# A change to a kernel

A Trainium2 kernel in raw Bass. Each change is traced through the code before it is run; then its result is given, and at the end why.

## The inputs

The reference program's inputs, by name, type and shape:

~~~text
x: float32 [16, 512, 128]
adj: float32 [512, 512]
L0_gnn_Wg0: float32 [128, 128]
L0_gnn_bg0: float32 [128]
L0_gnn_Wg1: float32 [128, 128]
L0_gnn_bg1: float32 [128]
L0_gnn_Wih: float32 [4, 512, 128]
L0_gnn_Whh: float32 [4, 512, 128]
L0_gnn_bih: float32 [4, 512]
L0_gnn_bhh: float32 [4, 512]
L1_gnn_alpha_train: float32 [512]
L1_gnn_w: float32 [128, 128]
L1_gnn_d: float32 [128]
L1_gnn_fc_in_w: float32 [128, 128]
L1_gnn_fc_in_b: float32 [128]
L2_gnn_W1: float32 [128, 128]
L2_gnn_b1: float32 [128]
L2_gnn_W2: float32 [128, 128]
L2_gnn_b2: float32 [128]
L3_gnn_W_lin: float32 [128, 128]
L3_gnn_W_val: float32 [128, 128]
L3_gnn_a: float32 [4, 32]
L3_gnn_W_out: float32 [128, 128]
L3_gnn_src: int32 [256]
L3_gnn_dst: int32 [256]
~~~

## The kernel

This version passes the check below. Parts that the changes do not touch are left out, as marked.

~~~python
from contextlib import ExitStack
import concourse.bass as bass
from concourse import mybir
F32 = mybir.dt.float32
I32 = mybir.dt.int32
ALU = mybir.AluOpType
ACT = mybir.ActivationFunctionType
AX = mybir.AxisListType
ds = bass.ds
P = 128
N = 512
C = N // P
B = 16
D = 128
TINY = 1e-30
HOUSE = N - 2
class Link:
    def __init__(self, eng, sem, lag=0):
        self.eng, self.sem, self.lag, self.n = eng, sem, lag, 0
# ... lines 20 to 27 left out
    def wait(self, back=0):
        self.eng.wait_ge(self.sem, self.n - back)
    def flush(self):
        self.eng.wait_ge(self.sem, self.n)
# ... lines 32 to 35 left out
    def restart(self):
        self.eng.sem_clear(self.sem)
        self.n = 0
def magnitude(dve, out, x):
    return dve.scalar_tensor_tensor(out=out, in0=x, scalar=-1.0, in1=x, op0=ALU.mult, op1=ALU.max)
def take(eng, sem, n=1):
    eng.wait_ge(sem, n)
    eng.sem_inc(sem, -n)
def allocators(nc, ctx):
    def sb(name, shape, dt=F32):
        return ctx.enter_context(nc.sbuf_tensor(name, shape, dt))
    def ps(name, shape, dt=F32):
        return ctx.enter_context(nc.psum_tensor(name, shape, dt))
    def sem(name):
        return ctx.enter_context(nc.semaphore(name))
    return sb, ps, sem
def laplacian(nc, k, adj, x):
    with ExitStack() as ctx:
        sb, ps, sem = allocators(nc, ctx)
        sums = sb("sums", [P, 8, C])
        dsel = sb("dsel", [P, C, P])
        dinv_row = ps("dinv_row", [P, N])
        turned = ps("turned", [P, 2, N])
# ... lines 59 to 100 left out
        def _(act):
            act.wait_ge(deg_ready, 1)
            act.activation(sums[:, 5, :], sums[:, 4, :], ACT.Sqrt).then_inc(root_ready, 1)
        @block.vector
        def _(dve):
# ... lines 106 to 113 left out
            for c in range(C):
                dve.wait_ge(turn_ready, c + 1)
                dve.tensor_copy(k.adj_t[:, c, :], turned[:, c % 2, :]).then_inc(turn_used, 1)
# ... lines 117 to 131 left out
            for c in range(C):
                dve.tensor_scalar(dsel[:, c, :], k.ident[:], inv[:, c:c + 1], None, ALU.mult).then_inc(diag_ready, 1)
# ... lines 134 to 140 left out
            for c in range(C):
                here = k.neg[:, c, c * P:(c + 1) * P]
# ... lines 143 to 146 left out
def tridiagonal(nc, k):
    with ExitStack() as ctx:
        sb, ps, sem = allocators(nc, ctx)
# ... lines 150 to 155 left out
        first = sb("first", [P, C, N])
# ... lines 157 to 226 left out
        def _(dve):
# ... lines 228 to 260 left out
            dve.nop().then_inc(opened, 1)
# ... lines 262 to 273 left out
            def step(j, row, c0, last):
                n = C - c0
                here, there = j % 2, 1 - j % 2
# ... lines 277 to 386 left out
            for p, base, steps, c0 in panels:
# ... lines 388 to 398 left out
                dve.nop().then_inc(opened, 1)
# ... lines 400 to 409 left out
            mark(dve.tensor_scalar(first[:, 0, P:2 * P], k.ident[:], A[:, C - 1, N - 2:N - 1], None, ALU.mult), "last")
            after("last")
            dve.nop().then_inc(set_up, 1)
# ... lines 413 to 418 left out
        def _(pe):
            def norm(j, c0):
                n = C - c0
                if n >= 3:
                    pe.matmul(norm_of(n), k.ones[:], xx_sum[:], start=True, stop=True).then_inc(norm_ready, 1)
# ... lines 424 to 452 left out
            for p, base, steps, c0 in panels:
                n = C - c0
                for j in range(steps):
# ... lines 456 to 483 left out
                    if n > 1:
                        pe.wait_ge(dve_did, pos["pp", row])
                        pe.matmul(totals[:, 0:2], k.ones[:], pp_sum[:], start=True, stop=True).then_inc(dot_ready, 1)
# ... lines 487 to 505 left out
            pe.matmul(change[:, 1, 0:P], k.ones[:], first[:, 0, P:2 * P], start=True, stop=True).then_inc(set_up, 1)
        @block.scalar
        def _(act):
            def casts(p, c0, where):
# ... lines 510 to 512 left out
                for r in range(c0, C):
                    if p:
                        act.wait_ge(dve_did, pos["changed", p, r])
                    act.copy(parts[:, 0, r, o:N], A[:, r, o:N]).then_inc(cast_ready, 1)
                for r in range(c0, C):
                    act.wait_ge(dve_did, pos["rest", p, r])
                    act.copy(parts[:, 1, r, o:N], rest[:, r, o:N]).then_inc(cast_ready, 1)
            act.wait_ge(set_up, 5)
            act.wait_ge(opened, 1)
            for p, base, steps, c0 in panels:
                n = C - c0
                casts(p, c0, None)
                for j in range(steps):
                    row = base + j
                    if j == 0:
                        if n == 1:
                            act.wait_ge(dve_did, pos["changed", p, C - 1])
                        act.copy(prod_e[:, c0:C, 0], A[:, c0:C, row + 1]).then_inc(column_ready, 1)
                    act.wait_ge(norm_ready, row + 1)
                    act.activation(root[:], norm_of(n)[:, 0:1], ACT.Sqrt, bias=tiny[:]).then_inc(root_ready, 1)
                    act.copy(vwv[:, c0:C, 1 - j % 2, 2], first[:, c0:C, row + 1]).then_inc(e_ready, 1)
                    act.wait_ge(dve_did, pos["tau", row])
                    act.activation(vwv[:, c0:C, 2 + j, 0:3:2], v[:, c0:C].unsqueeze(2).broadcast_to([P, n, 2]), ACT.Copy,
# ... lines 536 to 538 left out
                    if j + 1 < steps:
                        act.wait_ge(dve_did, pos["ae", row])
                        act.copy(prod_e[:, c0:C, 0], A[:, c0:C, row + 2]).then_inc(column_ready, 1)
                act.wait_ge(turned_ready, p + 1)
                act.copy(wv_t[0:4 * steps, c0 * P:N], change[0:4 * steps, 1, c0 * P:N]).then_inc(sides_ready, 1)
                act.activation(k.off[:, base:base + steps], off_panel[:, 0:steps], ACT.Copy, scale=-1.0)
                act.copy(k.tau[:, base:base + steps], tau_panel[:, 0:steps])
                act.copy(k.refl[:, c0:C, base:base + steps], vwv[:, c0:C, 2:2 + steps, 0])
# ... lines 547 to 550 left out
BLOCK = 8
SPLITS = (N // 32, N // 16, N // 8, N // 4, N // 2)
def eigenvalues(nc, k):
    L = C * CUTS
# ... lines 555 to 557 left out
    with ExitStack() as ctx:
        sb, ps, sem = allocators(nc, ctx)
# ... lines 560 to 582 left out
        moved = sb("moved", [P, C])
# ... lines 584 to 602 left out
        def _(act):
            act.nop().then_inc(poly_free, 2)
            with act.Fori(0, (1 + ROUNDS) * H // BLOCK // 2) as _:
                for b in range(2):
                    take(act, poly_full)
                    take(act, sign_free)
                    act.activation(sign[:, b], poly[:, b, :, 1:BLOCK + 2, :], ACT.Sign).then_inc(sign_full, 1)
                    act.drain().then_inc(poly_free, 1)
                    take(act, both_full)
                    take(act, agree_free)
                    act.activation(agree[:], both[:, :, 0:BLOCK * L], ACT.Abs).then_inc(agree_full, 1)
        @block.tensor
        def _(pe):
            pe.nop().then_inc(sign_free, 2)
            pe.nop().then_inc(agree_free, 1)
            pe.wait_ge(set_up, 2)
            def rows_of(b, way, s):
                return sign[:, b, way, s:s + BLOCK, :].rearrange("p s l -> p (s l)")
            def sweep():
                take(pe, total_clear)
                pe.matmul(total[:], identb[:], zero[:], start=True, stop=True, skip_group_check=True)
                with pe.Fori(0, H // BLOCK // 2) as _:
                    for b in range(2):
                        take(pe, sign_full)
                        for way in range(2):
                            here = both[:, way, 0:BLOCK * L]
                            pe.matmul(here, identb[:], rows_of(b, way, 0), start=True, stop=False)
                            last = pe.matmul(here, identb[:], rows_of(b, way, 1), start=False, stop=True)
                        last.then_inc(both_full, 1)
                        take(pe, agree_full)
                        pe.nop().then_inc(sign_free, 1)
                        for way in range(2):
                            last = pe.matmul(total[:], identb[:], agree[:, way, :], start=False, stop=True,
                                             skip_group_check=True)
# ... lines 637 to 639 left out
            take(pe, passed_ready)
            for g in range(C):
                for h in range(2):
                    last = pe.matmul(all_passed[:, g:g + 1], passed[:, h, g * P:(g + 1) * P], k.ones[:, 0:1],
                                     start=(h == 0), stop=(h == 1))
            last.then_inc(all_passed_ready, 1)
            with pe.Fori(0, ROUNDS) as _:
                sweep()
        @block.vector
        def _(dve):
            link = Link(dve, dve_link)
            dve.memset(zero[:], 0.0).then_inc(set_up, 1)
            dve.tensor_copy(identb[:], k.ident[:]).then_inc(set_up, 1)
# ... lines 653 to 655 left out
            for way, src in ((0, k.off[:, 0:H - 1]), (1, k.off[:, H:N - 1][:, ::-1])):
                link(dve.scalar_tensor_tensor(out=off2[:, way, 1:H], in0=src, scalar=-1.0, in1=src,
# ... lines 658 to 674 left out
            dve.nop().then_inc(total_clear, 1)
            take(dve, poly_free)
            link.restart()
            pair = Link(dve, dve_link, lag=1)
            def sweep():
                link(dve.memset(poly[:, 0, :, 0, :], 0.0))
                link(dve.memset(poly[:, 0, :, 1, :], 1.0))
                link.restart()
                for i in range(H // BLOCK // 4):
                    for turn in range(4):
                        b = turn % 2
                        for s in range(BLOCK):
                            row = i * (4 * BLOCK) + (turn * BLOCK + s)
                            last = s == BLOCK - 1
                            for way in range(2):
                                pair(dve.scalar_tensor_tensor(out=term[:, way, :], in0=flat, scalar=rows[:, way, row:row + 1],
                                                              in1=poly[:, b, way, s + 1, :], op0=ALU.subtract, op1=ALU.mult))
                            if last:
                                pair(dve.tensor_scalar(size2[:], poly[:, b, :, s:s + 2, :].bitcast(I32), EXPONENT, None,
                                                       ALU.bitwise_and))
                            for way in range(2):
                                pair(dve.scalar_tensor_tensor(out=poly[:, b, way, s + 2, :], in0=poly[:, b, way, s, :],
                                                              scalar=off2[:, way, row:row + 1], in1=term[:, way, :],
                                                              op0=ALU.mult, op1=ALU.subtract))
                                if last and way == 0:
                                    pair(dve.tensor_tensor(size[:], size2[:, :, 0, :], size2[:, :, 1, :], ALU.max))
                                elif last:
                                    pair(dve.tensor_scalar(size[:], size[:], -1.0, float(TOP), ALU.mult, ALU.add))
                        pair.flush()
                        dve.nop().then_inc(poly_full, 1)
                        newest = poly[:, b, :, BLOCK:BLOCK + 2, :]
                        take(dve, poly_free)
                        pair.now(dve.tensor_tensor(poly[:, 1 - b, :, 0:2, :], newest,
                                                   size[:].bitcast(F32).unsqueeze(2).broadcast_to([P, 2, 2, L]), ALU.mult))
                    pair.restart()
                p0, p1, r0, r1 = (poly[:, 0, way, s, :] for way in range(2) for s in range(2))
# ... lines 711 to 722 left out
                take(dve, total_ready)
                link(dve.tensor_reduce(count[:], total[:].rearrange("p (s l) -> p l s", l=L), AX.X, ALU.add))
                dve.nop().then_inc(total_clear, 1)
# ... lines 726 to 728 left out
            link.restart()
            for l in range(L):
                pair(dve.scalar_tensor_tensor(out=passed[:, l % 2, :], in0=need_row[:], scalar=count[:, l:l + 1],
                                              in1=passed[:, l % 2, :], op0=ALU.is_le, op1=ALU.add))
            pair.flush()
            dve.nop().then_inc(passed_ready, 1)
            take(dve, all_passed_ready)
            pair.now(dve.scalar_tensor_tensor(out=k.lam[:], in0=all_passed[:], scalar=width[:], in1=k.lam[:],
                                              op0=ALU.mult, op1=ALU.add))
            pair.restart()
            with dve.Fori(0, ROUNDS) as _:
                link(dve.tensor_scalar(width[:], width[:], 1.0 / (CUTS + 1), None, ALU.mult))
                link(dve.tensor_scalar(steps[:], k.iota[:, 1:CUTS + 1], width[:], None, ALU.mult))
                link(dve.tensor_tensor(cut[:], steps[:].unsqueeze(1).broadcast_to([P, C, CUTS]),
                                       k.lam[:].unsqueeze(2).broadcast_to([P, C, CUTS]), ALU.add))
                link.restart()
                sweep()
                link(dve.tensor_tensor(fewer[:], count[:].rearrange("p (g j) -> p g j", g=C),
                                       need[:].unsqueeze(2).broadcast_to([P, C, CUTS]), ALU.is_ge))
                link(dve.tensor_reduce(moved[:], fewer[:], AX.X, ALU.add))
                link(dve.scalar_tensor_tensor(out=k.lam[:], in0=moved[:], scalar=width[:], in1=k.lam[:],
                                              op0=ALU.mult, op1=ALU.add))
                link.restart()
            link(dve.tensor_scalar(width[:], width[:], 0.5, None, ALU.mult))
            link(dve.tensor_scalar(k.lam[:], k.lam[:], width[:], None, ALU.add))
STEPS = 8
def diffusion_terms(nc, k):
    dt = 1.0 / STEPS
    from math import comb
    with ExitStack() as ctx:
        sb, ps, sem = allocators(nc, ctx)
        half = sb("half", [P, N])
# ... lines 761 to 763 left out
        power = sb("power", [P, STEPS + 1, D])
        pi = sb("pi", [P, STEPS + 1, D])
        dcol = sb("dcol", [P, 1])
        S, q, M = k.S, k.M, k.M
        bank = ps("diff_ps", [P, 8, N])
# ... lines 769 to 774 left out
        def _(dve):
            link = Link(dve, dve_link)
            dve.wait_ge(sig, 1)
            link(dve.tensor_scalar(half[:], half[:], 0.5 * dt, None, ALU.mult))
            link(dve.tensor_tensor(S[:], k.adj_t[:], half[:].unsqueeze(1).broadcast_to([P, C, N]), ALU.mult))
            link(dve.tensor_scalar(keep[:], half[:], -1.0, 1.0 - dt, ALU.mult, ALU.add))
            for c in range(C):
                here = slice(c * P, (c + 1) * P)
                link(dve.tensor_tensor(keep[:, here], keep[:, here], k.ident[:], ALU.mult))
                link(dve.tensor_tensor(S[:, c, here], S[:, c, here], keep[:, here], ALU.add))
            link(dve.tensor_scalar(dcol[:], k.cols[:, 34:35], 0.0, 1.0, ALU.max, ALU.min))
            link(dve.tensor_scalar(scaled[:], k.sq_t[:, 0, :], dcol[:], dt, ALU.mult, ALU.mult))
            link(dve.tensor_copy(power[:, 0, :], k.ident[:]))
            ready.append(link.n)
            dve.wait_ge(pe_done, 1)
            link(dve.tensor_copy(W[:], bank[:, 0, 0:D]))
            link(dve.tensor_copy(power[:, 1, :], W[:]))
            ready.append(link.n)
            for j in range(2, STEPS + 1):
                dve.wait_ge(pe_done, j)
                link(dve.tensor_copy(power[:, j, :], bank[:, j % 2, 0:D]))
                ready.append(link.n)
            for i in range(STEPS + 1):
                link(dve.tensor_scalar(pi[:, i, :], power[:, STEPS - i, :], float(comb(STEPS, i)), None, ALU.mult))
            link(dve.memset(q[:], 0.0))
            for n in range(STEPS):
                for i in range(STEPS - n):
                    link(dve.scalar_tensor_tensor(out=q[:, i, :], in0=power[:, n, :], scalar=dt * comb(n + i, i),
                                                  in1=q[:, i, :], op0=ALU.mult, op1=ALU.add))
            ready.append(link.n)
            dve.wait_ge(pe_done, STEPS + 1)
            for i in range(STEPS + 1):
                link(dve.tensor_tensor(M[:, i, :], bank[:, 2 + i // 4, (i % 4) * D:(i % 4 + 1) * D], q[:, i, :], ALU.add))
                link(dve.tensor_copy(k.r[:, i, :], bank[0:1, 5 + i // 4, (i % 4) * D:(i % 4 + 1) * D]))
            link(dve.tensor_tensor(M[:, 0, :], M[:, 0, :], k.ident[:], ALU.add))
        @block.scalar
        def _(act):
            act.activation(half[:], k.alpha[:], ACT.Sigmoid).then_inc(sig, 1)
        @block.tensor
        def _(pe):
            pe.wait_ge(dve_link, ready[1])
            pe.matmul(bank[:, 0, 0:D], k.sq_t[:, 0, :], scaled[:], start=True, stop=True).then_inc(pe_done, 1)
            for j in range(2, STEPS + 1):
                pe.wait_ge(dve_link, ready[j])
                pe.matmul(bank[:, j % 2, 0:D], W[:], power[:, j - 1, :], start=True, stop=True).then_inc(pe_done, 1)
            pe.wait_ge(dve_link, ready[STEPS + 2])
            for i in range(STEPS + 1):
                pe.matmul(bank[:, 2 + i // 4, (i % 4) * D:(i % 4 + 1) * D], k.w[:, 4, :], pi[:, i, :], start=True, stop=True)
                last = pe.matmul(bank[0:1, 5 + i // 4, (i % 4) * D:(i % 4 + 1) * D], k.cols[:, 33:34], pi[:, i, :],
                                 start=True, stop=True)
            last.then_inc(pe_done, 1)
# ... lines 826 to 839 stand in the diff
        norm = sb("norm", [P, C])
        root = sb("vroot", [P, C])
        s = sb("s", [P, 24, C])
        one = sb("one", [P, 16])
        root_ready = sem("vroot_ready")
        norm_ready = sem("norm_ready")
        top_ready = sem("top_ready")
        tops_ready = sem("tops_ready")
        dve_link = sem("vec_dve_link")
        block = ctx.enter_context(nc.Block())
        @block.gpsimd
# ... lines 851 to 929 stand in the diff
            link(dve.tensor_tensor(piv[:, :, 0, :], k.diag[:].unsqueeze(2).broadcast_to([P, N, C]), lam_all, ALU.subtract))
# ... lines 931 to 950 stand in the diff
            offs = k.off[:].unsqueeze(1).broadcast_to([P, C, N])
            link(dve.tensor_tensor(gam[:], top, bottom, ALU.add))
            link(dve.tensor_tensor(gam[:], gam[:], diag, ALU.subtract))
            for g in range(C):
                link(dve.tensor_scalar(gam[:, g, :], gam[:, g, :], k.lam[:, g:g + 1], None, ALU.add))
            link(magnitude(dve, gam[:], gam[:]))
            link(dve.tensor_reduce(low[:], gam[:], AX.X, ALU.min))
            link(dve.tensor_scalar(k.work[:], k.iota[:], 1.0, None, ALU.add))
            for g in range(C):
                link(dve.scalar_tensor_tensor(out=mask[:, g, :], in0=gam[:, g, :], scalar=low[:, g:g + 1], in1=k.work[:],
                                              op0=ALU.is_le, op1=ALU.mult))
            link(dve.tensor_reduce(low[:], mask[:], AX.X, ALU.max))
            for g in range(C):
                link(dve.tensor_scalar(mask[:, g, :], mask[:, g, :], low[:, g:g + 1], None, ALU.is_equal))
            both = piv[:].rearrange("p k t g -> p (k t g)")
            link(dve.tensor_scalar(gam[:].rearrange("p g k -> p (g k)"), both[:, 0:C * N], 0.0, TINY, ALU.is_equal, ALU.mult))
            link(dve.tensor_tensor(both[:, 0:C * N], both[:, 0:C * N], gam[:].rearrange("p g k -> p (g k)"), ALU.add))
            link(dve.tensor_scalar(gam[:].rearrange("p g k -> p (g k)"), both[:, C * N:], 0.0, TINY, ALU.is_equal, ALU.mult))
            link(dve.tensor_tensor(both[:, C * N:], both[:, C * N:], gam[:].rearrange("p g k -> p (g k)"), ALU.add))
            link(dve.reciprocal(both, both))
            up, down = top, bottom
            link(dve.scalar_tensor_tensor(out=up, in0=top, scalar=-1.0, in1=offs, op0=ALU.mult, op1=ALU.mult))
            link(dve.memset(down[:, :, 0:1], 0.0))
            link(dve.scalar_tensor_tensor(out=down[:, :, 1:N], in0=bottom[:, :, 1:N], scalar=-1.0,
                                          in1=k.off[:, 0:N - 1].unsqueeze(1).broadcast_to([P, C, N - 1]),
                                          op0=ALU.mult, op1=ALU.mult))
            for g in range(C):
                link(dve.tensor_tensor_scan(gam[:, g, ::-1], up[:, g, ::-1], mask[:, g, ::-1], 0.0, ALU.mult, ALU.add))
                link(dve.tensor_tensor_scan(k.vec[:, g, :], down[:, g, :], mask[:, g, :], 0.0, ALU.mult, ALU.add))
            link(dve.tensor_tensor(k.vec[:], k.vec[:], gam[:], ALU.add))
            link(dve.tensor_tensor(k.vec[:], k.vec[:], mask[:], ALU.subtract))
            link(dve.tensor_tensor(gam[:], k.vec[:], k.vec[:], ALU.mult))
# ... lines 983 to 985 left out
            link(dve.reciprocal(norm[:], root[:]))
# ... lines 987 to 990 left out
            def join(m, c):
# ... lines 992 to 994 left out
                link(dve.tensor_tensor(a, k.vec[:, :, m - 1], norm[:], ALU.mult))
                link(dve.tensor_tensor(b, k.vec[:, :, m], norm[:], ALU.mult))
# ... lines 997 to 1002 left out
            signs(sign, k.vec[:, :, 0])
# ... lines 1004 to 1034 left out
            for g in range(C):
                link(dve.tensor_scalar(k.vec[:, g, :], k.vec[:, g, :], sign[:, g:g + 1], None, ALU.mult))
def back_transform(nc, k):
    LEVELS = 7
    with ExitStack() as ctx:
        sb, ps, sem = allocators(nc, ctx)
# ... lines 1041 to 1055 left out
        def _(pool):
            pool.affine_select(out=upper[:], in_=k.ones[:], compare_op=ALU.is_gt, fill=0.0, base=0,
                               pattern=[[1, P]], channel_multiplier=-1).then_inc(consts, 1)
        @block.tensor
        def _(pe):
            turn = [0]
            def mine(last):
                turn[0] += 1
                last.then_inc(pe_done, 1)
                pe.wait_ge(dve_done, turn[0])
            for c in range(C):
                for g in range(C):
                    last = pe.transpose(area[:, c, g * P:(g + 1) * P], k.vec[:, g, c * P:(c + 1) * P], k.ident[:])
# ... lines 1069 to 1074 left out
            for b in range(C):
                last = pe.transpose(area[:, b, 0:P], pw[:, 1, b, :], k.ident[:])
# ... lines 1077 to 1086 left out
            for b in range(C):
                for c in range(C):
                    last = pe.transpose(area[:, b, c * P:(c + 1) * P], k.refl[:, c, b * P:(b + 1) * P], k.ident[:])
# ... lines 1090 to 1099 left out
            for i in range(C):
                for c in range(C):
                    last = pe.transpose(area[:, i, c * P:(c + 1) * P], k.u[:, c, i * P:(i + 1) * P], k.ident[:])
            mine(last)
        @block.vector
        def _(dve):
            turn = [0]
            def theirs():
                turn[0] += 1
                dve.wait_ge(pe_done, turn[0])
# ... lines 1110 to 1112 left out
            for c in range(C):
                chain(dve.tensor_tensor(junk[:, c, :], k.tau[:, c * P:(c + 1) * P], k.ident[:], ALU.mult))
# ... lines 1115 to 1127 left out
            for b in range(C):
                chain(dve.tensor_tensor(inv[:, b, :], pw[:, 0, b, :], k.ident[:], ALU.add))
# ... lines 1130 to 1153 left out
            chain(dve.tensor_copy(k.u_t[:], area[:]))
            done()
def load(nc, k, ins):
    with ExitStack() as ctx:
        sb, ps, sem = allocators(nc, ctx)
# ... lines 1159 to 1161 left out
        square = sb("square", [P, 4, D])
        area = ps("load_area", [P, 4, N])
        loaded = sem("weights_loaded")
        turned = sem("weights_turned")
        used = sem("load_area_used")
        pool_link = sem("load_pool_link")
        vec = sem("vectors_loaded")
# ... lines 1169 to 1173 left out
        def _(act):
            def get(to, name, view):
                act.dma_start(to, view(ins[name])).then_inc(loaded, 16)
            get(wih[:], "L0_gnn_Wih", lambda w: w.rearrange("s (g r) d -> r (s g) d", r=P))
            get(whh[:], "L0_gnn_Whh", lambda w: w.rearrange("s (g r) d -> r (s g) d", r=P))
            for i, name in enumerate(("L1_gnn_w", "L3_gnn_W_lin", "L3_gnn_W_val", "L3_gnn_W_out")):
                get(square[:, i, :], name, lambda w: w)
            for i, name in enumerate(("L0_gnn_Wg0", "L0_gnn_Wg1", "L2_gnn_W1", "L2_gnn_W2", "L1_gnn_fc_in_w")):
# ... lines 1182 to 1184 left out
        def _(pool):
            pool.dma_start(stack[0:16, :], ins["L0_gnn_bih"].rearrange("s (g r) -> (s g) r", r=P)).then_inc(vec, 16)
            pool.dma_start(stack[16:32, :], ins["L0_gnn_bhh"].rearrange("s (g r) -> (s g) r", r=P)).then_inc(vec, 16)
            for i, name in enumerate(("L2_gnn_b1", "L1_gnn_fc_in_b", "L1_gnn_d")):
                pool.dma_start(stack[32 + i:33 + i, :], ins[name].rearrange("(o r) -> o r", o=1)).then_inc(vec, 16)
            pool.dma_start(stack[35:36, :], ins["L3_gnn_a"].rearrange("(o h) j -> o (h j)", o=1)).then_inc(vec, 16)
            for i, name in enumerate(("L0_gnn_bg0", "L0_gnn_bg1", "L2_gnn_b2")):
                pool.dma_start(k.rows[:, i, :], ins[name].rearrange("(o r) -> o r", o=1)).then_inc(vec, 16)
            pool.dma_start(k.alpha[:], ins["L1_gnn_alpha_train"].rearrange("(o n) -> o n", o=1)
                           .broadcast_to([P, N])).then_inc(vec, 16)
            for i, name in enumerate(("L3_gnn_src", "L3_gnn_dst")):
                pool.dma_start(k.edge_row[:, i, :], ins[name].rearrange("(o e) -> o e", o=1)
                               .broadcast_to([P, E])).then_inc(vec, 16)
            pool.wait_ge(vec, 16 * 12)
            pool.nop().then_inc(pool_link, 1)
        @block.tensor
        def _(pe):
            pe.wait_ge(loaded, 16 * 11)
            pe.wait_ge(pool_link, 1)
            for j, src in enumerate((wih, whh)):
                if j:
                    pe.wait_ge(used, 1)
                for s in range(4):
                    for g in range(4):
                        last = pe.transpose(area[:, s, g * P:(g + 1) * P], src[:, s * 4 + g, :], k.ident[:])
                last.then_inc(turned, 1)
            pe.wait_ge(used, 2)
            for i in range(4):
                pe.transpose(area[:, 0, i * P:(i + 1) * P], square[:, i, :], k.ident[:])
            pe.transpose(area[:, 1, 0:36], stack[0:36, :], k.ident[0:36, 0:36]).then_inc(turned, 1)
        @block.vector
        def _(dve):
            for j, to in enumerate((k.wih_t, k.whh_t)):
                dve.wait_ge(turned, j + 1)
                dve.tensor_copy(to[:], area[:].rearrange("p s (g r) -> p (s g) r", r=P)).then_inc(used, 1)
            dve.wait_ge(turned, 3)
# ... lines 1221 to 1225 left out
def graph_conv(nc, k):
    with ExitStack() as ctx:
        sb, ps, sem = allocators(nc, ctx)
# ... lines 1229 to 1231 left out
        bias = sb("gc_bias", [P, D])
        rowsum = sb("rowsum", [1, N])
        bank = [ps(f"gc{i}", [P, 2, N]) for i in range(4)]
# ... lines 1235 to 1239 left out
        def _(pe):
            pe.matmul(bank[3][:, 0, 0:D], k.ones[0:1, :], k.rows[0:1, 1, :], start=True, stop=True)
            for c in range(C):
                last = pe.matmul(bank[3][0:1, 1, :], k.ones[:, 0:1], k.adj_t[:, c, :], start=(c == 0), stop=(c == C - 1))
# ... lines 1244 to 1278 left out
        def _(dve):
            dve.wait_ge(ready[3], 1)
            dve.tensor_copy(bias[:], bank[3][:, 0, 0:D]).then_inc(bias_ready, 1)
# ... lines 1282 to 1284 left out
            for i in range(B + 2):
# ... lines 1286 to 1291 left out
                if 0 <= b:
# ... lines 1293 to 1295 left out
                    dve.tensor_tensor(mixed[:, b % 2, :, :], bank[2][:, b % 2, :].rearrange("p (c d) -> p c d", d=D),
                                      bias[:].unsqueeze(1).broadcast_to([P, C, D]), ALU.add).then_inc(done[2], 1)
# ... lines 1298 to 1310 left out
def lstms(nc, k):
    with ExitStack() as ctx:
        sb, ps, sem = allocators(nc, ctx)
# ... lines 1314 to 1318 left out
        bank = ps("gate_ps", [P, 2, 4, N])
# ... lines 1320 to 1332 left out
        def _(pe):
            for s, nb, nw in plan:
# ... lines 1335 to 1353 left out
                for slot in range(2):
                    take(pe, state_ready[slot])
                    pe.nop().then_inc(state_ready[slot], 1)
        @block.scalar
        def _(act):
            for slot in range(2):
                act.nop().then_inc(gates_read[slot], 1)
            for s, nb, nw in plan:
                w = (s - 1) * 4
                n = nb * nw
                with act.Fori(0, B // nb // 2) as _:
                    for t in range(s):
                        for slot in range(2):
                            take(act, gates_ready[slot])
                            gates = [g for g in range(4) if t or g != 1]
                            for g in gates:
                                last = act.activation(gate[:, slot, g, 0:n], bank[:, slot, g, 0:n], FUNCS[g],
                                                      bias=k.gate_bias[:, w + g:w + g + 1])
# ... lines 1372 to 1379 left out
        def _(dve):
            link = Link(dve, dve_link)
            for slot in range(2):
                dve.nop().then_inc(state_ready[slot], 1)
# ... lines 1384 to 1409 left out
        _, ps, sem = allocators(nc, ctx)
        bank = ps("turn_back", [P, 4, N])
# ... lines 1412 to 1429 left out
def layer_norm(nc, k, tag, out=None):
    R = C * B
    with ExitStack() as ctx:
        sb, _, sem = allocators(nc, ctx)
# ... lines 1434 to 1436 left out
        sq = sb("sq" + tag, [P, C, B, D])
# ... lines 1438 to 1445 left out
        def _(act):
            for c in range(C):
                act.wait_ge(centred, c + 1)
                act.activation(sq[:, c], k.x[:, c], ACT.Square).then_inc(squared, 1)
# ... lines 1450 to 1452 left out
        def _(dve):
            link = Link(dve, dve_link)
            per = lambda t, c: t[:, c * B:(c + 1) * B]
# ... lines 1456 to 1476 left out
def turn_x(nc, k):
    with ExitStack() as ctx:
        _, ps, sem = allocators(nc, ctx)
        bank = ps("turn_x", [P, 4, N])
# ... lines 1481 to 1498 left out
        def _(act):
            for b in range(1, B, 2):
                act.wait_ge(ready, b + 1)
                act.copy(k.h[:, b, :], bank[:, b % 4, :]).then_inc(used_act, 1)
def spectral(nc, k):
    with ExitStack() as ctx:
        sb, ps, sem = allocators(nc, ctx)
# ... lines 1506 to 1508 left out
        bias = sb("sp_bias", [P, D])
        bank = [ps(f"sp{i}", [P, 2, N]) for i in range(4)]
# ... lines 1511 to 1516 left out
        def _(pe):
            pe.matmul(bank[3][:, 0, 0:D], k.ones[0:1, :], k.rows[0:1, 2, :], start=True, stop=True).then_inc(bias_sent, 1)
# ... lines 1519 to 1542 left out
            for j in range(16):
                g, nt = j // C, j % C
# ... lines 1545 to 1553 left out
        def _(dve):
            dve.wait_ge(bias_sent, 1)
            dve.tensor_copy(bias[:], bank[3][:, 0, 0:D]).then_inc(bias_ready, 1)
            dve.wait_ge(bias_ready, 1)
            for i in range(B + 2):
# ... lines 1559 to 1564 left out
                if 0 <= b:
                    dve.wait_ge(ready[2], b + 1)
                    dve.tensor_tensor(res[:, :, b, :], bank[2][:, b % 2, :].rearrange("p (c d) -> p c d", d=D),
                                      bias[:].unsqueeze(1).broadcast_to([P, C, D]), ALU.add).then_inc(done[2], 1)
            for j in range(16):
                g, nt = j // C, j % C
                dve.wait_ge(ready[3], j + 1)
                to = k.x[:, nt, g * 4:g * 4 + 4, :]
# ... lines 1573 to 1582 left out
E = 256
HEADS = 4
EC = E // P
def attention(nc, k):
    DH = D // HEADS
    with ExitStack() as ctx:
        sb, ps, sem = allocators(nc, ctx)
# ... lines 1590 to 1602 left out
        pair = sb("pair", [P, 2, 2, E])
# ... lines 1604 to 1625 left out
        def _(pe):
            turn = [0]
            def theirs():
                turn[0] += 1
                pe.wait_ge(dve_done, turn[0])
# ... lines 1631 to 1659 left out
            pe.wait_ge(dve_done, turn[0])
            for b in range(0, B, 2):
                if b >= 4:
                    pe.wait_ge(dve_done, turn[0] + b // 2 - 1)
# ... lines 1664 to 1666 left out
            pe.wait_ge(dve_done, turn[0])
# ... lines 1668 to 1671 left out
            for e in range(EC):
                for g in range(B // 4):
                    if e * 4 + g >= 2:
                        pe.wait_ge(dve_done, turn[0] + e * 4 + g - 1)
# ... lines 1676 to 1680 left out
            pe.wait_ge(dve_done, turn[0])
            n = 0
            for b in range(0, B, 2):
                for h in range(HEADS):
                    if n >= 2:
                        pe.wait_ge(dve_done, turn[0] + n - 1)
# ... lines 1687 to 1690 left out
            pe.wait_ge(dve_done, turn[0])
# ... lines 1692 to 1698 left out
            for i in range(B + 1):
                if i < B:
                    if i >= 2:
                        pe.wait_ge(dve_done, turn[0] + i - 1)
# ... lines 1703 to 1705 left out
                if i >= 1:
                    b = i - 1
                    pe.wait_ge(dve_done, turn[0] + b + 1)
# ... lines 1709 to 1721 left out
        def _(dve):
            link = Link(dve, dve_link)
            turn = [0]
            def theirs():
                turn[0] += 1
                dve.wait_ge(pe_done, turn[0])
# ... lines 1728 to 1741 left out
            for h in range(HEADS):
                here = slice(h * DH, (h + 1) * DH)
# ... lines 1744 to 1754 left out
            dve.nop().then_inc(to_act, 1)
# ... lines 1756 to 1795 left out
            dve.nop().then_inc(to_act, 1)
# ... lines 1797 to 1807 left out
            for i in range(B + 1):
# ... lines 1809 to 1814 left out
                if i >= 1:
                    b = i - 1
                    dve.wait_ge(projected, b + 1)
                    to = k.x[:, :, b, :]
# ... lines 1819 to 1824 left out
        sb, _, sem = allocators(nc, ctx)
        k = Kept()
        k.ones = sb("ones", [P, P])
        k.ident = sb("ident", [P, P])
# ... lines 1829 to 1832 left out
        k.u_t = sb("u_t", [P, C, N])
# ... lines 1834 to 1845 left out
            k.adj = sb("adj_sb", [P, C, N])
# ... lines 1847 to 1869 left out
                k.S = sb("S", [P, C, N])
                k.M = sb("M", [P, STEPS + 1, D])
# ... lines 1872 to 1895 left out
~~~

## The check

Each version is built for the chip and then run in the instruction-level simulator with its race detector on. The run must end, and the outputs must be finite and agree with the reference within bounds. A version can fail by a data race, a semaphore race, a deadlock, NaN or inf, wrong values, a read of memory that it has not written, or a refusal by the build. The simulator fills memory that was never written with NaN and refuses most reads of bytes that still belong to an earlier tile.

## Change 1, to the kernel above

~~~diff
--- before.py
+++ after.py
@@ -826,14 +826,17 @@
 def vectors_and_diffusion(nc, k):
     with ExitStack() as ctx:
         sb, ps, sem = allocators(nc, ctx)
-        acc = sb("horner", [P, 2, C, 8, D])
+        S2, S3 = k.u_t, sb("S3", [P, C, N])
+        moved = sb("moved_x", [P, 2, 4, N])
+        acc = sb("horner", [P, C, 4, D])
+        S_rows = acc[:].rearrange("p c b d -> p c (b d)")
         bias = sb("horner_bias", [P, 2, C, D])
+        sums = sb("sums_of_rows", [1, 2, N])
         bank = ps("horner_ps", [P, 8, N])
         full = sem("horner_full")
         free = sem("horner_free")
-        bias_used = sem("horner_bias_used")
         piv = sb("piv", [P, N, 2, C])
-        sq = sb("sq", [P, N, 2])
+        sq = k.vec[:, 0:2, :].rearrange("p c (n t) -> p (c n) t", t=2)
         rec = sb("rec", [P, 2, C])
         gam, mask = k.adj, k.u
         low = sb("low", [P, C])
@@ -851,79 +854,118 @@
         def _(pool):
             pool.wait_ge(top_ready, 1)
             pool.partition_all_reduce(one[:, 1:2], one[:, 0:1], P, bass.bass_isa.ReduceOp.max).then_inc(tops_ready, 1)
+        ORDER = [("turn", c) for c in range(C)] + [("once", b) for b in range(4)]
+        ORDER += [("square", c) for c in range(C)] + [("twice", b) for b in range(4)]
+        ORDER += [("cube", c) for c in range(C)] + [("sum", j) for j in range(2)] + [("bias", g) for g in (2, 1)]
+        for q in range(B // 4):
+            if q:
+                ORDER += [(power, q * 4 + b) for b in range(4) for power in ("once", "twice")]
+            for g in (2, 1, 0):
+                ORDER += [(q, g, nt) for nt in range(C)]
+                if (q, g) == (0, 2):
+                    ORDER.append(("bias", 0))
+        place = {step: n for n, step in enumerate(ORDER)}
+        def needed(step):
+            kind = step[0]
+            if kind == "square":
+                return place["turn", C - 1]
+            if kind == "twice" or step == ("sum", 1):
+                return place["square", C - 1]
+            if kind == "cube":
+                return place["square", C - 1]
+            if kind == "bias":
+                return place[("sum", 1) if step[1] == 2 else ("bias", step[1] + 1)]
+            if kind in range(B // 4):
+                return max(place["once", kind * 4 + 3], place["twice", kind * 4 + 3])
+            return -1
+        def held(q, g, c):
+            return acc[:, c, :, :] if g == 1 else k.x[:, c, q * 4:q * 4 + 4, :]
+        def turned(b, j):
+            return moved[:, j - 1, b % 4, :] if j else k.h[:, b, :]
         @block.tensor
         def _(pe):
-            def rows_of(half, j):
-                return half * 2 + j // C, j % C
-            for i in range(STEPS, -1, -1):
-                if i < STEPS:
-                    take(pe, bias_used, C)
-                for nt in range(C):
-                    here = bank[:, nt, 0:D]
-                    last = pe.matmul(here, k.ones[0:1, :], k.r[:, i, :], start=True, stop=(i == STEPS))
-                    if i < STEPS:
-                        for c in range(C):
-                            last = pe.matmul(here, k.S[:, c, nt * P:(nt + 1) * P], bias[:, (i + 1) % 2, c, :],
-                                             start=False, stop=(c == C - 1))
-                    last.then_inc(full, 1)
-            take(pe, bias_used, C)
-            def step(half, i, src, last_step=False):
-                for j in range(8):
-                    g, nt = rows_of(half, j)
-                    if nt == 0:
-                        take(pe, free, C)
-                    here = bank[:, j, :]
-                    if src is not None:
-                        for c in range(C):
-                            pe.matmul(here, k.S[:, c, nt * P:(nt + 1) * P],
-                                      acc[:, src, c, j // C * 4:j // C * 4 + 4, :].rearrange("p b d -> p (b d)"),
-                                      start=(c == 0), stop=False)
-                    if last_step:
-                        pe.matmul(here.rearrange("p (b d) -> p b d", d=D), k.ident[:],
-                                  bias[:, 0, nt:nt + 1, :].broadcast_to([P, 4, D]), start=False, stop=False)
+            for n, step in enumerate(ORDER):
+                kind, i = step[0], step[1]
+                here = bank[:, n % 8, :]
+                first = max(n - 7, needed(step) + 1)
+                if first > 0:
+                    pe.wait_ge(free, first)
+                if kind == "turn":
+                    for c in range(C):
+                        last = pe.transpose(here[:, c * P:(c + 1) * P], k.S[:, c, i * P:(i + 1) * P], k.ident[:])
+                elif kind in ("square", "cube"):
+                    right = k.S if kind == "square" else S2
+                    for c in range(C):
+                        last = pe.matmul(here, S_rows[:, c, i * P:(i + 1) * P], right[:, c, :], start=(c == 0),
+                                         stop=(c == C - 1))
+                elif kind in ("once", "twice"):
+                    by = k.S if kind == "once" else S2
+                    for c in range(C):
+                        last = pe.matmul(here, k.x[:, c, i, :], by[:, c, :], start=(c == 0), stop=(c == C - 1))
+                elif kind == "sum":
+                    by = S2 if i else k.S
+                    for c in range(C):
+                        last = pe.matmul(here[0:1, :], k.ones[:, 0:1], by[:, c, :], start=(c == 0), stop=(c == C - 1))
+                elif kind == "bias":
+                    for nt in range(C):
+                        there = here[:, nt * D:(nt + 1) * D]
+                        for j in range(3):
+                            left = sums[0:1, j - 1, nt * P:(nt + 1) * P] if j else k.ones[0:1, :]
+                            last = pe.matmul(there, left, k.r[:, 3 * i + j, :], start=(j == 0), stop=(j == 2 and i == 2))
+                        if i < 2:
+                            for c in range(C):
+                                last = pe.matmul(there, S3[:, c, nt * P:(nt + 1) * P], bias[:, (i + 1) % 2, c, :],
+                                                 start=False, stop=(c == C - 1))
+                else:
+                    q, g, nt = step
+                    def ahead(c):
+                        return pe.matmul(here, S3[:, c, nt * P:(nt + 1) * P],
+                                         held(q, g + 1, c).rearrange("p b d -> p (b d)"), start=(c == 0),
+                                         stop=(c == C - 1 and g == 1))
+                    if g < 2:
+                        pe.wait_ge(free, max(first, place[q, g + 1, 0] + 1))
+                        ahead(0)
                     for b in range(4):
-                        last = pe.matmul(here[:, b * D:(b + 1) * D], k.h[:, g * 4 + b, nt * P:(nt + 1) * P],
-                                         k.M[:, ds(i, 1), :].rearrange("p i d -> p (i d)"),
-                                         start=(src is None), stop=(src is None or b == 3))
-                    last.then_inc(full, 1)
-            for half in range(2):
-                step(half, STEPS, None)
-                step(half, STEPS - 1, 0)
-                with pe.Fori(0, (STEPS - 2) // 2) as n:
-                    step(half, n * -2 + (STEPS - 2), 1)
-                    step(half, n * -2 + (STEPS - 3), 0)
-                step(half, 0, 1, last_step=True)
+                        for j in range(3):
+                            last = pe.matmul(here[:, b * D:(b + 1) * D], turned(q * 4 + b, j)[:, nt * P:(nt + 1) * P],
+                                             k.M[:, 3 * g + j, :], start=(j == 0 and g == 2), stop=(j == 2 and g == 2))
+                    if g < 2:
+                        pe.wait_ge(free, max(place[q, g + 1, C - 1], place["bias", 0]) + 1)
+                        for c in range(1, C):
+                            last = ahead(c)
+                    if g == 0:
+                        last = pe.matmul(here.rearrange("p (b d) -> p b d", d=D), k.ident[:],
+                                         bias[:, 0, nt:nt + 1, :].broadcast_to([P, 4, D]), start=False, stop=True)
+                last.then_inc(full, 1)
         @block.scalar
         def _(act):
-            def evacuate(half, to):
-                for j in range(8):
-                    g, nt = half * 2 + j // C, j % C
-                    take(act, full)
-                    there = k.x[:, nt, g * 4:g * 4 + 4, :] if to is None else acc[:, to, nt, j // C * 4:j // C * 4 + 4, :]
-                    act.copy(there, bank[:, j, :].rearrange("p (b d) -> p b d", d=D)).then_inc(free, 1)
-            act.nop().then_inc(free, 2 * C)
-            for i in range(STEPS, -1, -1):
-                for nt in range(C):
-                    take(act, full)
-                    act.copy(bias[:, i % 2, nt, :], bank[:, nt, 0:D]).then_inc(bias_used, 1)
-            for half in range(2):
-                evacuate(half, 0)
-                evacuate(half, 1)
-                with act.Fori(0, (STEPS - 2) // 2 - half) as _:
-                    evacuate(half, 0)
-                    evacuate(half, 1)
-                if half:
-                    evacuate(half, 0)
+            for n, step in enumerate(ORDER):
+                kind, i = step[0], step[1]
+                here = bank[:, n % 8, :]
+                if step == (B // 4 - 1, 1, 0):
                     act.wait_ge(norm_ready, 1)
                     act.activation(root[:], norm[:], ACT.Sqrt).then_inc(root_ready, 1)
-                    evacuate(half, 1)
-                evacuate(half, None)
+                act.wait_ge(full, n + 1)
+                if kind == "turn":
+                    to = S_rows[:, i, :]
+                elif kind in ("square", "cube"):
+                    to = (S2 if kind == "square" else S3)[:, i, :]
+                elif kind in ("once", "twice"):
+                    to = turned(i, 1 if kind == "once" else 2)
+                elif kind == "sum":
+                    to, here = sums[:, i, :], here[0:1, :]
+                elif kind == "bias":
+                    to = bias[:, i % 2, :, :].rearrange("p c d -> p (c d)")
+                else:
+                    q, g, nt = step
+                    to, here = held(q, g, nt), here.rearrange("p (b d) -> p b d", d=D)
+                act.copy(to, here).then_inc(free, 1)
         @block.vector
         def _(dve):
             link = Link(dve, dve_link)
             link(dve.tensor_tensor(k.work[:, 0:N], k.off[:], k.off[:], ALU.mult))
             link(dve.tensor_scalar(k.work[:, 0:N], k.work[:, 0:N], 1e-36, -1.0, ALU.max, ALU.mult))
-            link(dve.memset(sq[:], 0.0))
+            link(dve.memset(sq, 0.0))
             link(dve.tensor_copy(sq[:, 1:N, 0], k.work[:, 0:N - 1]))
             link(dve.tensor_copy(sq[:, 1:N, 1], k.work[:, 0:N - 1][:, ::-1]))
             lam_all = k.lam[:].unsqueeze(1).broadcast_to([P, N, C])
@@ -931,20 +973,16 @@
             link(dve.tensor_tensor(piv[:, :, 1, :], k.diag[:, ::-1].unsqueeze(2).broadcast_to([P, N, C]), lam_all,
                                    ALU.subtract))
             link.restart()
-            per = 7
             pair = Link(dve, dve_link, lag=1)
-            with dve.Fori(0, (N - 1) // per) as i:
-                for j in range(per):
-                    def pivots(way, shift):
-                        return piv[:, ds(i * per + (j + shift), 1), way, :].rearrange("p o g -> p (o g)")
-                    for way in range(2):
-                        pair(dve.reciprocal(rec[:, way, :], pivots(way, 0)))
-                    for way in range(2):
-                        pair(dve.scalar_tensor_tensor(out=pivots(way, 1), in0=rec[:, way, :],
-                                                      scalar=sq[:, ds(i * per + (j + 1), 1), way], in1=pivots(way, 1),
-                                                      op0=ALU.mult, op1=ALU.add))
-                pair.flush()
-                pair.restart()
+            for row in range(N - 1):
+                for way in range(2):
+                    pair(dve.reciprocal(rec[:, way, :], piv[:, row, way, :]))
+                for way in range(2):
+                    pair(dve.scalar_tensor_tensor(out=piv[:, row + 1, way, :], in0=rec[:, way, :],
+                                                  scalar=sq[:, row + 1, way:way + 1], in1=piv[:, row + 1, way, :],
+                                                  op0=ALU.mult, op1=ALU.add))
+            pair.flush()
+            link.restart()
             top = piv[:, :, 0, :].rearrange("p k g -> p g k")
             bottom = piv[:, ::-1, 1, :].rearrange("p k g -> p g k")
             diag = k.diag[:].unsqueeze(1).broadcast_to([P, C, N])
~~~

### Trace

1. The diff, hunk by hunk.
 - Allocation: `acc` shrinks to [P, C, 4, D], and `S_rows` is a view of it. `S2` becomes `k.u_t`. `S3`, `moved` and `sums` are new, `sq` becomes a view of `k.vec`, and `bias_used` goes.
 - A list `ORDER` with `place`, `needed`, `held` and `turned` is new.
 - The PE body becomes one loop over `ORDER`, using bank `n % 8` and cumulative waits on `free`.
 - The ACT body becomes the matching loop with `full`. The `Sqrt` moves to step (3, 1, 0).
 - DVE: `memset(sq, 0.0)`. The pivot loop is unrolled over 511 rows, and `link.restart()` replaces `pair.restart()` at its end.

2. Space per partition. Removed: the old `acc`, 2*4*8*128*4 = 32768 bytes, and the old `sq`, 4096, together 36864. Added: `S3` 8192, `moved` 16384, the new `acc` 8192, and `sums` 4096 (one partition, but the bytes are reserved on all), together 36864. Net growth is zero. PSUM is still `bank` [P, 8, N], eight banks of 2 KiB.

3. Length of `ORDER`. turn 0-3, once 4-7, square 8-11, twice 12-15, cube 16-19, sum 20-21, bias 2 and bias 1 at 22-23. Then q=0: g=2 at 24-27, bias 0 at 28, g=1 at 29-32, g=0 at 33-36. Each later q takes 8 + 12 = 20, so there are 97 steps, 0 to 96. The keys in `place` are distinct.

4. Can PE and ACT wait on each other for ever? Before step n PE waits `free` at `max(n - 7, needed(step) + 1)`. Every place returned by `needed` is below n, so the value is at most n. For step 8 it is max(1, 4) = 4, and for step 12 it is max(5, 12) = 12. At step 29 (0, 1, 0) the inner waits are place 24 + 1 = 25 and max(27, 28) + 1 = 29, which is exactly n. ACT waits `full` at n + 1, which PE posts once per step. Each semaphore has one incrementing engine and is never lowered, so a wait value has one meaning. The removed `nop` credit of 2*C is not needed, since `first` is 0 at step 0. No cycle is present.

5. Bank reuse. Step 8 writes bank 0 after at least one `free`, meaning copy 0 is done. Step 96 waits at least 89, so copy 88 has left bank 0. ACT reads bank n only after the last matmul of step n, and the Trainium skill's TensorE page says matmuls complete in program order. PE and ACT therefore never meet in a bank.

6. Does the `S_rows` alias collide with `acc`? The first write through `held` at g=1 is ACT step 29, after `full` 30. The last reads of `S_rows` are the cube matmuls, 16-19, finished earlier in PE order. At q=1 the `acc` write follows all reads by (0, 0, nt) for the same reason.

7. `k.x` is both source and destination. Step once reads `k.x[:, c, i, :]` for batches of its own q. `held(q, 2, c)` overwrites the same four batches, but only after `full` passes twice of q. For q=1 the batches are 4-7, untouched by q=0. The g=0 result goes back to `k.x` after every g=1 matmul has read it, and g=0 itself reads `acc`. `moved` slot b % 4 is rewritten at q=1 by ACT copies that follow `full` of the (0, 0, 3) step. All of these close.

8. Does `k.x` hold the input? The old code only wrote `k.x` here and read `k.h`. `turn_x` fills `k.h` from a bank, and its source and the call order stand in lines left out. Its name and the matching layouts suggest `k.x` is the untransposed form, but the printed lines do not prove that it is intact at this point. The same limit covers aliasing of `k.u_t`, which is printed as its own tensor; `back_transform`, which reads `k.vec`, writes it at its end.

9. The algebra. A turn gives row block i of S^T: `S_rows[iP+p, n] = S[n, iP+p]`. Square then sums S[iP+p, r] S[r, n], which is S², and cube gives S·S² = S³. Once gives (S^T x)^T in [d, n] form, the layout that `k.h` has as lhsT. The old step applied S^T through `k.S` as lhsT, and `ahead` applies (S³)^T the same way. Indices `3 * g + j` cover 0 to 8, matching `STEPS + 1` = 9 slots of `M`. Nine powers regroup exactly as three groups of three.

10. The bias. `sums` row j is 1^T S or 1^T S², so the outer products with `k.r[:, 3 * i + j, :]` give the powers' constant terms. Bias 2 goes to slot 0, bias 1 to slot 1, and bias 0 to slot 0 after reading slot 1. Waits: bias 2 needs sum 1 copied (22), bias 1 needs 23, bias 0 needs 24. g=0 reads slot 0 after place of bias 0 + 1 = 29. Every operand has K=1 on partition 0 on both sides.

11. Accumulation flags. The PSUM page of the Trainium skill says a first matmul clears the bits of its whole bank. At g=2 the region for b=0 ends before b=1 starts, so the clear costs nothing. At g<2 `ahead(0)` starts the full 512 columns, later ones have start False, and the stop falls on the last full-width matmul: c=3 for g=1, the identity one for g=0. Bias regions nt finish one before the next starts. Sums are intact.

12. `sq` in `k.vec`: two groups of 512 floats split as (c n) = 512 by t = 2, contiguous, so the merge is legal. The memset and two copies write it before the loop. The next printed writer of `k.vec` is the scan, well after the loop and chained by `link`. PE and ACT do not touch `k.vec` in this function.

13. The pivot loop. With lag 1, the two reciprocals and two updates put each dependence two instructions apart: the update of way 0 reads `rec` way 0 from two before, and the next row's reciprocal reads `piv` from two before. Reuse of `rec` is also two apart. The count reaches 511*4 = 2044. `pair.flush()` waits for all of it, then `link.restart()` clears the same `dve_link` and sets `link.n` to 0. `pair.n` keeps 2044; would that matter? Only if `pair` is called again, and no printed later line does; lines 983 to 1034 are partly left out.

14. The `Sqrt` at (3, 1, 0): ACT blocks on `norm_ready`, and DVE reaches that without any diffusion result. PE merely stalls meanwhile.

15. Weighing. No printed line yields a race, hang or wrong sum. The riskiest new access is the read of `k.x` in once and its overwrite through `held`. The overwrite is closed by `act.wait_ge(full, n + 1)`; the earlier content rests on unprinted lines. The forecast is a pass.

Verdict before the run: it passes the check (chance of passing: 80 in 100).

### Result

The version passed the check. It also gave the right result on a Trainium2 chip.

## Why change 1 passed

A near version failed with a data race:

~~~text
RaceCondition: Single-core race (core 0)
READ(adj_sb) without proper synchronization with prior op WRITE(adj_sb) which is DVE instruction #23597, but this READ is only synchronized with DVE instructions through #23596.
Prior Instruction I-62512 : DVE TensorTensor wait:S[vec_dve_link]>=2044 out=[dt.float32@adj_sb_set:[[2048, 128], [1, 2048]]] in=[dt.float32@piv_set:[[4096, 128], [1, 4], [8, 512]], dt.float32@piv_set+4092:[[4096, 128], [1, 4], [-8, 512]]] op=AluOpType.add  update:S[vec_dve_link]++1
[cut]
~~~

From that version to this one (the hunks that bear on the fault; one other is left out):

~~~diff
--- before.py
+++ after.py
@@ -984,4 +983,5 @@
                                                   op0=ALU.mult, op1=ALU.add))
             pair.flush()
+            link.restart()
             top = piv[:, :, 0, :].rearrange("p k g -> p g k")
             bottom = piv[:, ::-1, 1, :].rearrange("p k g -> p g k")
~~~

The easiest place to break is the hand-over from `pair` to `link`. Both count on the one semaphore `dve_link`, each with its own `n`. The earlier `link.restart()` leaves `link.n` at 0, and the unrolled loop then raises `dve_link` to 511 * 4 = 2044 through `pair`.

`pair.flush()` waits for all 2044, so the following `link.restart()` clears a settled semaphore and sets `link.n` to 0 again. Count and semaphore agree, and each later `link` wait stands for its own instruction.

The near version lacked only that line here. `dve_link` stayed at 2044, so small waits from `link` were already met. The message fits: the writer is the `TensorTensor` I-62512, the add into `gam` (`adj_sb`) with inputs from `piv`. It carries `wait:S[vec_dve_link]>=2044`, which is the flush. It is instruction #23597, and the read is synchronised only through #23596. The message does not print the reader; likely it is the next line, which subtracts `diag` from `gam`.

The deciding rule comes from the code and the message. The Trainium skill's VectorE page agrees that the per-op DRAIN does not make a same-engine read after a write safe, and names a semaphore among the cures. How `link` issues its waits is in lines left out.

The trace in hindsight. The forecast was right. Step 13 decided it: it recounted 2044, noted the flush, and saw that `link.restart()` clears the same semaphore. It then tested only the stale `pair.n`, and did not say that without the clear `link` waits are met at once by the 2044.

Step 10 is false in "Every operand has K=1 on partition 0": for `i < 2` the `S3[:, c, ...]` and `bias` operands span 128 partitions.

Step 8 left open what `k.x` holds and whether `k.u_t` is free; the correct outputs settle both for this test. Step 14 rested partly on left-out lines about `norm_ready`; the completed run settles that there is no hang.

To carry over. When two counters share one semaphore and a change unrolls a loop that reset it, check that the semaphore is cleared, after a full wait, before the other counter issues its next wait.
